# A change to a kernel

A Trainium2 kernel in Tile for eight cores. Each change is traced through the code before it is run; then its result is given, and at the end why.

## The inputs

From the reference program:

~~~python
kernel_name = 'mk_adj_resnorm_d2_adj_r2_b83687'
~~~

The reference program's inputs, by name, type and shape, before any split over the cores:

~~~text
x: bfloat16 [16, 512, 128]
adj: bfloat16 [16, 512, 512]
L0_gnn_w_se: bfloat16 [3, 128]
L0_gnn_b_se: bfloat16 [3]
L0_gnn_conv1_w: bfloat16 [128, 128, 1]
L0_gnn_bn1_g: bfloat16 [128]
L0_gnn_bn1_b: bfloat16 [128]
L0_gnn_bn1_m: bfloat16 [128]
L0_gnn_bn1_v: bfloat16 [128]
L0_gnn_conv2_w: bfloat16 [128, 128, 17]
L0_gnn_bn2_g: bfloat16 [128]
L0_gnn_bn2_b: bfloat16 [128]
L0_gnn_bn2_m: bfloat16 [128]
L0_gnn_bn2_v: bfloat16 [128]
L0_gnn_w_msg: bfloat16 [128, 128]
L0_gnn_b_msg: bfloat16 [128]
L0_gnn_w_ih: bfloat16 [384, 256]
L0_gnn_b_ih: bfloat16 [384]
L0_gnn_w_hh: bfloat16 [384, 128]
L0_gnn_b_hh: bfloat16 [384]
L1_gnn_W: bfloat16 [128, 128]
L1_gnn_bW: bfloat16 [128]
L1_gnn_wai: bfloat16 [1, 128]
L1_gnn_bai: bfloat16 [1]
L1_gnn_waj: bfloat16 [1, 128]
L1_gnn_baj: bfloat16 [1]
~~~

## The kernel

This version passes the check below.

~~~python
import concourse.tile as tile
from concourse import bass, mybir
from concourse.libnrt import ArmIdentity, fabric_of
AF = mybir.ActivationFunctionType
OP = mybir.AluOpType
ET = mybir.EngineType
BF = mybir.dt.bfloat16
I16 = mybir.dt.int16
F32 = mybir.dt.float32
F32R = mybir.dt.float32r
ALL = ("core_a", "core_b", "hbm")
NB, N, D, TAPS, PAD = 2, 512, 128, 17, 8
MASK_NEG, SINK_NEG = -9000000000000000.0, -1000000000.0
def input_shard_spec():
    return {"x": (ALL, None, None), "adj": (ALL, None, None)}
class Bank:
    def __init__(self, shape, dt, name):
        self.shape, self.dt, self.name = shape, dt, name
        self.users, self.ap, self.spare = 0, None, 0
class Step:
    def __init__(self, ways, reads, writes, bias, lag):
        self.tilt, self.hold, self.pick = 0, 0, -1
        self.ways, self.reads, self.writes, self.bias, self.lag = ways, reads, writes, bias, lag
        self.eng, self.cost, self.fn = ways[0]
        self.deps, self.succ = {}, []
        self.banks = [k for k in reads if isinstance(k, Bank)]
class Plan:
    LAT = {("PE", "PE"): 0, ("V", "V"): 127, ("A", "A"): 142, ("G", "G"): 98, ("G", "V"): 80, ("V", "G"): 190, ("V", "A"): 128,
           ("A", "V"): 152, ("A", "G"): 70, ("V", "PE"): 150, ("A", "PE"): 155}
    def __init__(self):
        self.steps, self.seen_w, self.seen_r, self.bias = [], {}, {}, 0
    def add(self, ways, reads=(), writes=(), lag=0):
        s = Step(ways, list(reads), list(writes), self.bias, lag)
        for k in s.reads:
            for w in self.seen_w.get(k, ()):
                s.deps[w] = True
        for k in s.writes:
            for r in self.seen_r.get(k, ()):
                s.deps[r] = True
            if isinstance(k, Bank):
                for w in self.seen_w.get(k, ()):
                    s.deps[w] = True
        for k in s.reads:
            self.seen_r.setdefault(k, []).append(s)
        for k in s.writes:
            if isinstance(k, Bank):
                self.seen_w[k] = [s]
                self.seen_r[k] = []
            else:
                self.seen_w.setdefault(k, []).append(s)
        for k in set(s.reads + s.writes):
            if isinstance(k, Bank):
                k.users += 1
        s.deps.pop(s, None)
        self.steps.append(s)
        return s
    def lat(self, a, b):
        return a.lag + self.LAT.get((a, b), 200 if a == "PE" else 170 if b == "PE" else 140)
    def order(self, arrivals, engine_free):
        steps = self.steps
        for s in steps:
            s.succ = []
        for s in steps:
            for d in s.deps:
                d.succ.append(s)
        for s in reversed(steps):
            s.rank = s.cost + max([s.lag + self.LAT.get((s.eng, t.eng), 150) + t.rank for t in s.succ], default=0)
        for s in steps:
            s.prio = s.rank + s.bias + s.tilt
            s.at = {}
            s.base = max([arrivals[k] for k in s.reads if k in arrivals], default=0)
            s.left = len(s.deps)
        left = {}
        for s in steps:
            for k in set(s.reads + s.writes):
                if isinstance(k, Bank):
                    left[k] = left.get(k, 0) + 1
        free_at, banks, where, ticks, reader = dict(engine_free), [0] * 8, {}, {}, {}
        todo = [s for s in steps if not s.left]
        out, end_all = [], 0
        while todo:
            best = None
            for s in todo:
                need = [k for k in s.writes if isinstance(k, Bank) and k not in where]
                t0 = 0
                if need:
                    ok = [b for b in banks if b is not None]
                    if len(ok) <= max(k.spare for k in need):
                        continue
                    t0 = min(ok)
                way = None
                for w in s.ways if s.pick < 0 else s.ways[s.pick:s.pick + 1]:
                    t = max(t0, s.base, s.at.get(w[0], 0), free_at[w[0]])
                    for k in s.banks:
                        if k in reader and reader[k][0] != w[0]:
                            t = max(t, reader[k][1] + 140)
                    if way is None or t + w[1] < way[0] + way[1][1]:
                        way = (t, w)
                key = (way[0] + s.hold, -s.prio)
                if best is None or key < best[0]:
                    best = (key, s, need, way)
            assert best, "no bank can be freed"
            _, s, need, (t, w) = best
            got = []
            for k in need:
                i = min((b, i) for i, b in enumerate(banks) if b is not None)[1]
                banks[i] = None
                where[k] = i
                got.append((k, i))
            cost = w[1]
            if w[0] == "PE":
                tick = int((t + 1906) // 3413)
                cost *= 1.0 if ticks.get(tick - 1, 0) > 1570 else 1.62
                ticks[tick] = ticks.get(tick, 0) + w[1]
            end = t + cost
            free_at[w[0]] = end
            for k in s.banks:
                if k not in reader or reader[k][1] < end:
                    reader[k] = (w[0], end)
            end_all = max(end_all, end)
            out.append((s, w, t, got))
            todo.remove(s)
            for u in s.succ:
                for x in u.ways:
                    u.at[x[0]] = max(u.at.get(x[0], 0), end + s.lag + self.LAT.get((w[0], x[0]), 200 if w[0] == "PE" else 170 if x[0] == "PE" else 140))
                u.left -= 1
                if not u.left:
                    todo.append(u)
            for k in set(s.reads + s.writes):
                if isinstance(k, Bank):
                    left[k] -= 1
                    if not left[k]:
                        banks[where[k]] = end + 190
        assert len(out) == len(steps), "unplaced steps"
        return end_all, out
    def emit(self, order, alloc):
        for s, w, t, got in order:
            for k, i in got:
                k.ap = alloc(k, i)
            w[2]()
GH = "nmpT{}"
YH = "n{}"
GATE = (0, 0)
ONE_S = (1, 1)
ADD_M = (1, 1)
HALF = (1, 1)
ON_PE = (0, 1)
BIAS_Z = (0, 1)
SPLIT_Y = (0, 0)
TILT = []
HOLD = []
PICK = []
GATHERS = [[(0, 4)], [(0, 2), (2, 4)]]
def kernel(tc, ins, outs):
    nc = tc.nc
    V, S, T, G = nc.vector, nc.scalar, nc.tensor, nc.gpsimd
    out = outs[0]
    PIECES = 3
    with tc.sbuf_pool(name="const", bufs=1) as cp, tc.psum_pool(name="banks", bufs=1) as pp:
        def const(shape, dt, name):
            return cp.tile(shape, dt, name=name)
        land = const([128, 8, NB, 512], BF, "land")
        with tc.collective(replica_groups=[list(range(8))], shared_outs=[land[:]], sems=PIECES) as cc, \
                tc.manual_schedule():
            body(tc, nc, V, S, T, G, ins, out, const, pp, land, cc)
def body(tc, nc, V, S, T, G, ins, out, const, pp, land, cc):
    idle = const([128, 512], BF, "idle")
    V.memset(idle[:], 0.0)
    ident = const([128, 128], BF, "ident")
    ones = const([128, 128], BF, "ones")
    V.memset(ones[:], 1.0)
    G.affine_select(out=ident[:], in_=ones[:], compare_op=OP.is_equal, fill=0.0, base=0,
                    pattern=[[-1, 128]], channel_multiplier=1)
    xN = const([128, NB, 4, D], BF, "xN")
    wse = const([3, D], BF, "wse")
    vB = const([4, D], BF, "vB")
    vD = const([4, D], BF, "vD")
    vC = const([9, D], BF, "vC")
    c1N = const([128, D], BF, "c1N")
    c2N = const([128, D * TAPS], BF, "c2N")
    adjN = const([128, NB, 4, N], BF, "adjN")
    wihN = const([128, 3, 2 * D], BF, "wihN")
    whhN = const([128, 3, D], BF, "whhN")
    wmN = const([128, D], BF, "wmN")
    WN = const([128, D], BF, "WN")
    bmrow = const([128, D], BF, "bmrow")
    bab = const([128, 2], BF, "bab")
    V.memset(bmrow[:], 0.0)
    V.memset(bab[:], 0.0)
    ld = nc.sync.dma_start
    bnv = ["bn1_v", "bn2_v", "bn1_g", "bn2_g", "bn1_m", "bn2_m", "bn1_b", "bn2_b"]
    def tokens(src):
        return src.rearrange("(h p k) d -> p h k d", h=2, k=2)
    def tiles(dst):
        return dst.rearrange("p (h k) d -> p h k d", h=2)
    def row(q, t, i, name):
        q(out=t[i:i + 1, :], in_=ins["L0_gnn_" + name][None, :])
    ld(out=tiles(xN[:, 0]), in_=tokens(ins["x"][0]))
    ld(out=wse[:], in_=ins["L0_gnn_w_se"][:, :])
    ld(out=tiles(xN[:, 1]), in_=tokens(ins["x"][1]))
    ld(out=tiles(adjN[:, 0]), in_=tokens(ins["adj"][0]))
    for i in range(3):
        row(ld, vB, i, bnv[i])
    row(G.dma_start, vB, 3, bnv[3])
    ld(out=c1N[:], in_=ins["L0_gnn_conv1_w"].rearrange("o i k -> o (i k)"))
    ld(out=c2N[:], in_=ins["L0_gnn_conv2_w"].rearrange("o i k -> o (i k)"))
    ld(out=wmN[:], in_=ins["L0_gnn_w_msg"][:, :])
    ld(out=bmrow[0:1], in_=ins["L0_gnn_b_msg"][None, :])
    ld(out=wihN[:], in_=ins["L0_gnn_w_ih"].rearrange("(g p) i -> p g i", p=128))
    ld(out=whhN[:], in_=ins["L0_gnn_w_hh"].rearrange("(g p) i -> p g i", p=128))
    ld(out=tiles(adjN[:, 1]), in_=tokens(ins["adj"][1]))
    ld(out=WN[:], in_=ins["L1_gnn_W"][:, :])
    for i in range(4):
        row(G.dma_start, vD, i, bnv[4 + i])
    nhalf = const([128, 4], F32, "nhalf")
    V.memset(nhalf[:], -0.5)
    warm = const([128, 4], F32, "warm")
    S.activation(warm[:], nhalf[:], AF.Exp)
    share = const([128, 128], BF, "share")
    V.memset(share[:], 1.0 / 128)
    root = const([128, 2], BF, "root")
    V.memset(root[0:64], 0.07177734375 / 64)
    V.memset(root[64:128], ((4e-5 * D) ** 0.5 - 0.07177734375) / 64)
    Wrep = const([128, 96], BF, "Wrep")
    V.memset(Wrep[:], 0.0)
    hpad = const([128, NB, 2, 266], BF, "hpad")
    V.memset(hpad[:, :, :, 0:4], 0.0)
    V.memset(hpad[:, :, :, 260:], 0.0)
    zS = [const([128, 4, 129], BF, f"zS{b}") for b in range(NB)]
    wide = [const([128, 4, N + 1], F32, f"wd{b}") for b in range(NB)]
    R = [const([96, 512], F32R, f"R{b}") for b in range(NB)]
    L = [const([96, 512], F32R, f"L{b}") for b in range(NB)]
    for b in range(NB):
        V.memset(zS[b][:, :, 128:129], 1.0)
        V.memset(wide[b][:, :, 512:513], -SINK_NEG)
        if not b:
            V.memset(R[b][32:64].bitcast(F32), -1.0)
            V.memset(L[b][0:32].bitcast(F32), -1.0)
    cen = const([128, 128], BF, "cen")
    cenm = const([128, 128], BF, "cenm")
    plan = Plan()
    def dcost(n, x=1.0):
        return 65 + n / 0.96 / x
    def acost(n, aps=0, sb=0):
        return (93 if sb else 51) + 0.833 * n + 93 * aps
    def dve(n, fn, r, w, x=1.0):
        plan.add([("V", dcost(n, x), fn)], r, w)
    def act(n, fn, r, w, aps=0, sb=0):
        plan.add([("A", acost(n, aps, sb), fn)], r, w)
    def pool(cost, fn, r, w, lag=0):
        plan.add([("G", cost, fn)], r, w, lag)
    def pe(n, fn, r, w):
        plan.add([("PE", 0.514 * n, fn)], r, w)
    def evac(n, dst, src, r, w, x=1.0):
        plan.add([("V", dcost(n, x), lambda: V.tensor_copy(dst, src())), ("A", acost(n), lambda: S.copy(dst, src()))], r, w)
    def either(n, fn, r, w, x=1.0):
        plan.add([("V", dcost(n, x), lambda: fn(V)), ("G", (2.2 if x > 1 else 2.4) * n + 30, lambda: fn(G))], r, w)
    def mm(bank, sub, lhsT, rhs, start, stop, n, r):
        pe(n, lambda: T.matmul(sub(bank.ap), lhsT=lhsT, rhs=rhs, start=start, stop=stop, skip_group_check=True),
           r, [bank])
    def load_vc():
        for k, (dst, src) in enumerate(((vC[0:3, :], ins["L0_gnn_b_ih"].rearrange("(g p) -> g p", p=128)),
                                        (vC[3:6, :], ins["L0_gnn_b_hh"].rearrange("(g p) -> g p", p=128)),
                                        (vC[6:7, :], ins["L1_gnn_wai"][:, :]), (vC[7:8, :], ins["L1_gnn_waj"][:, :]),
                                        (vC[8:9, :], ins["L1_gnn_bW"][None, :]), (bab[0:1, 0:1], ins["L1_gnn_bai"][None, :]),
                                        (bab[0:1, 1:2], ins["L1_gnn_baj"][None, :]))):
            pool(500, lambda dst=dst, src=src: G.dma_start(out=dst, in_=src), [], ["vC" if k < 5 else "bab"], 2000)
    def stay_warm():
        for k in range(4):
            p = Bank([128, 512], F32, f"warm{k}")
            p.spare = 2
            mm(p, whole, idle[:, 0:128], idle[:], True, True, 512, ["warm"])
    def warm_up():
        p = Bank([128, 512], F32, "warmps")
        for k in range(4):
            mm(p, whole, idle[:, 0:128], idle[:], True, True, 512, [])
    whole = lambda ap: ap[:]
    xT = [const([128, 512], BF, f"xT{b}") for b in range(NB)]
    msg = [const([128, 4, 128], BF, f"msg{b}") for b in range(NB)]
    wmT = const([128, 128], BF, "wmT")
    def tposes(bank, srcs, r, n=128, k=128):
        def go():
            for i, s in enumerate(srcs):
                T.transpose(bank.ap[:, i] if len(srcs) > 1 else bank.ap[:], s, ident[0:k, 0:k])
        pe(n * len(srcs), go, r, [bank])
    def x_front(b):
        p = Bank([128, 4, 128], BF, f"xTp{b}")
        tposes(p, [xN[:, b, j] for j in range(4)], [f"x{b}"])
        evac(512, xT[b][:], lambda: p.ap[:].rearrange("p j q -> p (j q)"), [p], [f"xT{b}"], 2)
    def wse_prep():
        p = Bank([128, 3], BF, "wsep")
        tposes(p, [wse[:]], ["wse"], 3, 3)
        dve(9, lambda: V.tensor_copy(Wrep[:].rearrange("c (k w) -> c k w", w=32)[:, :, 0:3],
                                     p.ap[:].unsqueeze(1).broadcast_to([128, 3, 3])), [p], ["Wrep"])
    def sim(b):
        p2 = Bank([96, 512], F32, f"SS{b}")
        if ONE_S[b]:
            p = p2
        else:
            p = Bank([64, 512], F32, f"S{b}")
            mm(p, whole, Wrep[:, 0:64], xT[b][:], True, True, 512, ["Wrep", f"xT{b}"])
        mm(p2, whole, Wrep[:], xT[b][:], True, True, 512, ["Wrep", f"xT{b}"])
        h = 0.5 ** 0.5
        act(512, lambda: S.activation(R[b][0:32], p.ap[0:32], AF.Square, scale=h), [p], [f"RL{b}"])
        act(512, lambda: S.activation(L[b][32:64], p.ap[32:64], AF.Square, scale=h), [p], [f"RL{b}"])
        evac(512, R[b][64:96], lambda: p2.ap[64:96], [p2], [f"RL{b}"])
        evac(512, L[b][64:96], lambda: p2.ap[64:96], [p2], [f"RL{b}"])
    def wm_prep():
        p = Bank([128, 128], BF, "wmp")
        tposes(p, [wmN[:]], ["wm"])
        evac(128, wmT[:], lambda: p.ap[:], [p], ["wmT"], 2)
    bmb = const([128, 128], BF, "bmb")
    def bm_prep():
        p = Bank([128, 128], F32, "bmp")
        mm(p, whole, ones[:], bmrow[:], True, True, 128, ["bm"])
        evac(128, bmb[:], lambda: p.ap[:], [p], ["bmb"])
    def message(b):
        p = Bank([128, 4, 128], F32, f"msgp{b}")
        def go():
            if not ADD_M[b]:
                T.matmul(p.ap[:], lhsT=ones[:], rhs=bmrow[:].unsqueeze(1).broadcast_to([128, 4, 128]),
                         start=True, stop=False, skip_group_check=True)
            for j in range(4):
                T.matmul(p.ap[:, j], lhsT=xT[b][:, 128 * j:128 * j + 128], rhs=wmT[:], start=(ADD_M[b] and j == 0),
                         stop=(j == 3), skip_group_check=True)
        if ADD_M[b]:
            pe(512, go, ["wmT", f"xT{b}"], [p])
            pre = const([128, 4, 128], BF, f"pre{b}")
            dve(512, lambda: V.tensor_tensor(pre[:], p.ap[:], bmb[:].unsqueeze(1).broadcast_to([128, 4, 128]), OP.add),
                [p, "bmb"], [f"pre{b}"])
            plan.add([("V", dcost(512, 4), lambda: V.tensor_scalar(msg[b][:], pre[:], 0.0, None, OP.max)),
                      ("A", acost(512, 0, 1), lambda: S.activation(msg[b][:], pre[:], AF.Relu))], [f"pre{b}"], [f"msg{b}"])
        else:
            pe(1044, go, ["bm", "wmT", f"xT{b}"], [p])
            plan.add([("A", acost(512), lambda: S.activation(msg[b][:], p.ap[:], AF.Relu)),
                      ("V", dcost(512), lambda: V.tensor_scalar(msg[b][:], p.ap[:], 0.0, None, OP.max))], [p], [f"msg{b}"])
    nmpT = [const([128, 512], BF, f"nmpT{b}") for b in range(NB)]
    def nmp(b):
        pn = Bank([128, 512], F32, f"pn{b}")
        for h in range(2):
            pa = Bank([128, 2, 4, 128], BF, f"pa{b}{h}")
            pa.spare = 3
            for i in range(2):
                def go(i=i, pa=pa, h=h):
                    for j in range(4):
                        T.transpose(pa.ap[:, i, j], adjN[:, b, j].rearrange("p (h q k) -> p h k q", h=2, k=2)[:, h, i],
                                    ident[:])
                pe(512, go, [f"adj{b}"], [pa])
            for i in range(2):
                jm = 2 * h + i
                p = Bank([128, 512], F32, f"pe{b}{jm}")
                p.spare = 1
                e = const([128, 512], BF, f"E{b}{jm}")
                a = const([128, 512], BF, f"A{b}{jm}")
                mm(p, whole, L[b][:, 128 * jm:128 * jm + 128], R[b][:], True, True, 512, [f"RL{b}"])
                act(512, lambda e=e, p=p: S.activation(e[:], p.ap[:], AF.Exp, scale=2.0), [p], [f"E{b}{jm}"])
                dve(512, lambda e=e, a=a, pa=pa, i=i: V.tensor_tensor(
                    a[:], e[:], pa.ap[:, i].rearrange("q j p -> q (j p)"), OP.mult), [f"E{b}{jm}", pa], [f"A{b}{jm}"], 2)
                mm(pn, whole, msg[b][:, jm], a[:], jm == 0, jm == 3, 512, [f"msg{b}", f"A{b}{jm}"])
        evac(512, nmpT[b][:], lambda: pn.ap[:], [pn], [f"nmpT{b}"])
    w1T = const([128, 128], BF, "w1T")
    w2T = const([128, TAPS, 128], BF, "w2T")
    sc = const([128, 2], F32, "sc")
    bi = const([128, 2], F32, "bi")
    tb = const([128, 2], F32, "tb")
    rs = const([128, 2], F32, "rs")
    rs2 = const([128, 2], F32, "rs2")
    cols = const([128, 4], F32, "cols")
    cold = const([128, 4], F32, "cold")
    dg2 = const([128, 128], BF, "dg2")
    def conv_prep():
        p = Bank([128, 4], BF, "vBp")
        tposes(p, [vB[:]], ["vB"], 4, 4)
        dve(8, lambda: V.tensor_copy(cols[:, 0:4], p.ap[:]), [p], ["cols"])
        dve(8, lambda: V.tensor_scalar(rs[:], cols[:, 0:2], 1e-5, None, OP.add), ["cols"], ["rs"])
        pool(664, lambda: G.tensor_tensor(rs2[:], rs[:], nhalf[:, 0:2], OP.pow), ["rs"], ["rs2"])
        dve(8, lambda: V.tensor_tensor(sc[:], cols[:, 2:4], rs2[:], OP.mult), ["rs2", "cols"], ["sc"])
        dve(128, lambda: V.tensor_scalar(dg2[:], ident[:], sc[:, 1:2], None, OP.mult), ["sc"], ["dg2"])
        pd = Bank([128, 4], BF, "vDp")
        tposes(pd, [vD[:]], ["vD"], 4, 4)
        dve(8, lambda: V.tensor_copy(cold[:], pd.ap[:]), [pd], ["cold"])
        dve(8, lambda: V.tensor_tensor(tb[:], cold[:, 0:2], sc[:], OP.mult), ["sc", "cold"], ["tb"])
        dve(8, lambda: V.tensor_tensor(bi[:], cold[:, 2:4], tb[:], OP.subtract), ["tb", "cold"], ["bi"])
        p1 = Bank([128, 128], BF, "w1p")
        tposes(p1, [c1N[:]], ["c1"])
        evac(128, w1T[:], lambda: p1.ap[:], [p1], ["w1T"], 2)
        c2v = c2N[:].rearrange("o (i k) -> o k i", k=TAPS)
        for k0 in range(0, TAPS, 4):
            kn = min(4, TAPS - k0)
            pw = Bank([128, 4, 128], F32, f"w2p{k0}")
            def go(p=pw, k0=k0, kn=kn):
                for k in range(kn):
                    T.matmul(p.ap[:, k], lhsT=c2v[:, k0 + k], rhs=dg2[:], start=(k == 0), stop=True,
                             skip_group_check=True)
            pe(128 * kn, go, ["c2", "dg2"], [pw])
            evac(128 * kn, w2T[:, k0:k0 + kn], lambda p=pw, kn=kn: p.ap[:, 0:kn], [pw], [f"w2T{k0 // 4}"])
        taps = w2T[:, 0:16].rearrange("i (a two) o -> i two a o", two=2)
        either(1024, lambda o: o.tensor_tensor(wsum[:], taps[:, 0], taps[:, 1], OP.add), [f"w2T{k}" for k in range(4)], ["wsum"], 2)
    xcT = [const([128, 512], BF, f"xcT{b}") for b in range(NB)]
    wsum = const([128, 8, 128], BF, "wsum")
    PARTS = [[(0, 256), (256, 512)] if HALF[b] else [(0, 512)] for b in range(NB)]
    def conv(b):
        p = Bank([128, 512], F32, f"c1{b}")
        mm(p, whole, w1T[:], xT[b][:], True, True, 512, ["w1T", f"xT{b}"])
        act(512, lambda: S.activation(hpad[:, b, :, 4:260].rearrange("c k (h p) -> c k h p", h=2),
                                      p.ap[:].rearrange("c (h k p) -> c k h p", h=2, k=2), AF.Relu,
                                      bias=bi[:, 0:1], scale=sc[:, 0:1]), [p, "bi", "sc"], [f"h{b}"], 2)
        ev, od = hpad[:, b, 0], hpad[:, b, 1]
        mix = const([128, 264], BF, f"mix{b}")
        either(264, lambda o: o.tensor_tensor(mix[:], od[:, 0:264], ev[:, 1:265], OP.add), [f"h{b}"], [f"mix{b}"], 2)
        pe_, po_ = Bank([128, 257], F32, f"ce{b}"), Bank([128, 256], F32, f"co{b}")
        for a in range(9):
            mm(pe_, whole, w2T[:, 2 * a], ev[:, a:a + 257], a == 0, a == 8, 257, [f"w2T{a // 2}", f"h{b}"])
        for a in range(8):
            mm(po_, whole, w2T[:, 2 * a + 1], od[:, a:a + 256], a == 0, a == 7, 256, [f"w2T{a // 2}", f"h{b}"])
        eS = const([128, 257], F32, f"eS{b}")
        evac(257, eS[:], lambda: pe_.ap[:], [pe_], [f"eS{b}"])
        ue, to = [const([128, 256], F32, f"{nm}{b}") for nm in ("ue", "to")]
        dve(256, lambda: V.tensor_tensor(to[:], po_.ap[:], eS[:, 1:257], OP.add), [po_, f"eS{b}"], [f"to{b}"])
        dve(256, lambda: V.tensor_tensor(ue[:], po_.ap[:], eS[:, 0:256], OP.add), [po_, f"eS{b}"], [f"ue{b}"])
        hp = lambda ap: ap.rearrange("d (h p) -> d h p", h=2)
        xk = xT[b][:].rearrange("d (h k p) -> d k h p", h=2, k=2)
        ck = xcT[b][:].rearrange("d (h k p) -> d k h p", h=2, k=2)
        ve, t2, vo = const([128, 256], BF, f"ve{b}"), const([128, 256], F32, f"t2{b}"), const([128, 256], BF, f"vo{b}")
        either(256, lambda o: o.tensor_tensor(t2[:].rearrange("d (h p) -> d h p", h=2), xk[:, 1], hp(to[:]), OP.subtract),
               [f"to{b}", f"xT{b}"], [f"t2{b}"])
        either(256, lambda o: o.tensor_tensor(hp(ve[:]), xk[:, 0], hp(ue[:]), OP.add), [f"ue{b}", f"xT{b}"], [f"ve{b}"])
        every = [f"xcT{b}{t}" for t in range(len(PARTS[b]))]
        plan.add([("V", dcost(256, 4) + 63, lambda: V.tensor_scalar(ck[:, 0], hp(ve[:]), bi[:, 1:2], 0.0, OP.add, OP.max)),
                  ("A", acost(256, 1, 1), lambda: S.activation(ck[:, 0], hp(ve[:]), AF.Relu, bias=bi[:, 1:2]))],
                 [f"ve{b}", "bi"], every)
        for t, (lo, hi) in enumerate(PARTS[b]):
            conv_part(b, t, lo // 2, hi // 2, mix, t2, vo, ck)
    def conv_part(b, t, lo, hi, mix, t2, vo, ck):
        n = hi - lo
        q = Bank([128, n], F32, f"cs{b}{t}")
        for a in range(9):
            lhsT, key = (wsum[:, a], "wsum") if a < 8 else (w2T[:, 16], "w2T4")
            mm(q, whole, lhsT, mix[:, a + lo:a + hi], a == 0, a == 8, n, [key, f"mix{b}"])
        dve(n + 64, lambda: V.scalar_tensor_tensor(vo[:, lo:hi], q.ap[:], bi[:, 1:2], t2[:, lo:hi], OP.add, OP.add),
            [q, "bi", f"t2{b}"], [f"vo{b}{t}"])
        dst = ck[:, 1, lo // 128:hi // 128]
        src = vo[:, lo:hi].rearrange("d (h p) -> d h p", p=128)
        plan.add([("V", dcost(n, 4), lambda: V.tensor_scalar(dst, src, 0.0, None, OP.max)),
                  ("A", acost(n, 0, 1), lambda: S.activation(dst, src, AF.Relu))], [f"vo{b}{t}"], [f"xcT{b}{t}"])
    wihT = const([128, 2, 3, 128], BF, "wihT")
    whhT = const([128, 3, 128], BF, "whhT")
    WT = const([128, 128], BF, "WT")
    vi8 = const([128, 1], BF, "vi8")
    vj8 = const([128, 128], BF, "vj8")
    vj2 = const([128, 128], BF, "vj2")
    C8 = const([128, 1], F32, "C8")
    bWb = const([128, 128], BF, "bWb")
    bWrep = const([128, 128], BF, "bWrep")
    Cc = const([128, 1], F32, "Cc")
    cab = const([128, 2], F32, "cab")
    brz0 = const([128, 2], F32, "brz0")
    brz = const([128, 2], F32, "brz")
    bn = const([128, 2], F32, "bn")
    cb = const([128, 9], BF, "cb")
    def gate_prep():
        for h in range(2):
            p = Bank([128, 3, 128], BF, f"wih{h}")
            tposes(p, [wihN[:, g, 128 * h:128 * h + 128] for g in range(3)], ["wih"])
            evac(384, wihT[:, h], lambda p=p: p.ap[:], [p], [f"wihT{h}"], 2)
        dve(128, lambda: V.tensor_scalar(whhN[:, 2], whhN[:, 2], 0.5, None, OP.mult), ["whh"], ["whhh"], 4)
        p2 = Bank([128, 3, 128], BF, "whhp")
        tposes(p2, [whhN[:, g] for g in range(3)], ["whh", "whhh"])
        evac(384, whhT[:], lambda: p2.ap[:], [p2], ["whhT"], 2)
        p3 = Bank([128, 9], BF, "vCp")
        tposes(p3, [vC[:]], ["vC"], 9, 9)
        dve(9, lambda: V.tensor_copy(cb[:], p3.ap[:]), [p3], ["cb"])
        dve(2, lambda: V.tensor_tensor(brz0[:], cb[:, 0:2], cb[:, 3:5], OP.add), ["cb"], ["brz0"])
        dve(2, lambda: V.tensor_scalar(brz[:], brz0[:], 0.5, None, OP.mult), ["brz0"], ["brz"])
        dve(2, lambda: V.tensor_scalar(bn[:, 1:2], cb[:, 5:6], 0.5, None, OP.mult), ["cb"], ["bn1"])
        dve(2, lambda: V.tensor_tensor(bn[:, 0:1], cb[:, 2:3], bn[:, 1:2], OP.add), ["cb", "bn1"], ["bn0"])
    def attn_prep():
        p = Bank([128, 128], F32, "WTp")
        mm(p, whole, WN[:], cen[:], True, True, 128, ["W", "cen"])
        evac(128, WT[:], lambda: p.ap[:], [p], ["WT"])
        p2 = Bank([128, 2], F32, "vvp")
        mm(p2, whole, WN[:], cb[:, 6:8], True, True, 10, ["W", "cb"])
        dve(1, lambda: V.tensor_scalar(vi8[:], p2.ap[:, 0:1], 0.8, None, OP.mult), [p2], ["vi8"])
        plan.add([("V", dcost(128), lambda: V.tensor_scalar(vj8[:], p2.ap[:, 1:2].broadcast_to([128, 128]), 0.8, None, OP.mult)),
                  ("A", acost(128), lambda: S.activation(vj8[:], p2.ap[:, 1:2].broadcast_to([128, 128]), AF.Copy, scale=0.8))],
                 [p2], ["vj8"])
        plan.add([("V", dcost(128), lambda: V.tensor_scalar(vj2[:], p2.ap[:, 1:2].broadcast_to([128, 128]), 0.2, None, OP.mult)),
                  ("A", acost(128), lambda: S.activation(vj2[:], p2.ap[:, 1:2].broadcast_to([128, 128]), AF.Copy, scale=0.2))],
                 [p2], ["vj2"])
        dve(128, lambda: V.tensor_copy(bWrep[:], cb[:, 8:9].broadcast_to([128, 128])), ["cb"], ["bWrep"])
        p3 = Bank([128, 136], F32, "bWp")
        def go():
            T.matmul(p3.ap[:, 0:128], lhsT=bWrep[:], rhs=cen[:], start=True, stop=True, skip_group_check=True)
            T.matmul(p3.ap[:, 128:130], lhsT=bWrep[:], rhs=cb[:, 6:8], start=False, stop=False, skip_group_check=True)
            T.matmul(p3.ap[:, 128:130], lhsT=ones[:], rhs=bab[:], start=False, stop=True, skip_group_check=True)
        pe(150, go, ["bWrep", "cb", "bab", "cen"], [p3])
        evac(128, bWb[:], lambda: p3.ap[:, 0:128], [p3], ["bWb"])
        dve(2, lambda: V.tensor_copy(cab[:], p3.ap[:, 128:130]), [p3], ["cab"])
        dve(1, lambda: V.tensor_tensor(Cc[:], cab[:, 0:1], cab[:, 1:2], OP.add), ["cab"], ["Cc"])
        dve(1, lambda: V.tensor_scalar(C8[:], Cc[:], 0.8, None, OP.mult), ["Cc"], ["C8"])
    x1T = [const([128, 512], BF, f"x1T{b}") for b in range(NB)]
    x1 = [const([128, 4, 128], BF, f"x1{b}") for b in range(NB)]
    SQ = float(D) ** 0.5
    def gru(b):
        tiles_ = [const([128, 512], BF, f"{nm}{b}") for nm in ("tr", "tz", "q", "zm", "w", "n", "e", "wq", "x3")]
        x3 = tiles_[-1]
        plan.add([("V", dcost(512, 4), lambda: V.tensor_scalar(x3[:], xT[b][:], 3.0, None, OP.mult)),
                  ("G", 1452, lambda: G.tensor_scalar(x3[:], xT[b][:], 3.0, None, OP.mult))], [f"xT{b}"], [f"x3{b}"])
        for t, (lo, hi) in enumerate(PARTS[b]):
            gru_part(b, t, lo, hi, *tiles_)
    def gru_part(b, u, lo, hi, tr, tz, q, zm, w, n, e, w0, x3):
        c, N_, B = slice(lo, hi), hi - lo, f"{b}{u}"
        for dst, name, g in ((tr, "r", 0), (tz, "z", 1)):
            p = Bank([128, N_], F32, f"{name}{B}")
            p.spare = 1
            mm(p, whole, wihT[:, 1, g], nmpT[b][:, c], True, False, N_, ["wihT1", f"nmpT{b}"])
            mm(p, whole, whhT[:, g], xT[b][:, c], False, False, N_, ["whhT", f"xT{b}"])
            mm(p, whole, wihT[:, 0, g], xcT[b][:, c], False, True, N_, ["wihT0", f"xcT{B}"])
            act(N_, lambda p=p, dst=dst, g=g: S.activation(dst[:, c], p.ap[:], AF.Tanh, scale=0.5, bias=brz[:, g:g + 1]),
                [p, "brz"], [f"t{name}{B}"], 1)
        pg = Bank([128, N_], F32, f"ghn{B}")
        pg.spare = 1
        mm(pg, whole, whhT[:, 2], xT[b][:, c], True, True, N_, ["whhT", f"xT{b}", GH.format(b)])
        dve(N_ + 64, lambda: V.scalar_tensor_tensor(q[:, c], pg.ap[:], bn[:, 1:2], tr[:, c], OP.add, OP.mult),
            [f"tr{B}", pg, "bn1"], [f"q{B}"])
        more = GATE[b]
        if not more:
            plan.add([("V", dcost(N_, 4), lambda: V.tensor_scalar(zm[:, c], tz[:, c], -1.0, None, OP.add)),
                      ("G", 2.9 * N_ + 20, lambda: G.tensor_scalar(zm[:, c], tz[:, c], -1.0, None, OP.add))], [f"tz{B}"], [f"zm{B}"])
            def wpool():
                G.tensor_tensor(w0[:, c], tz[:, c], xT[b][:, c], OP.mult)
                G.tensor_tensor(w[:, c], w0[:, c], x3[:, c], OP.add)
            plan.add([("V", dcost(N_ + 64), lambda: V.scalar_tensor_tensor(w[:, c], tz[:, c], 3.0, xT[b][:, c], OP.add, OP.mult)),
                      ("G", 4.4 * N_ + 100, wpool)], [f"tz{B}", f"xT{b}", f"x3{b}"], [f"wx{B}"])
            terms = [(w, f"wx{B}", cen), (e, f"e{B}", cenm)]
        else:
            plan.add([("V", dcost(N_, 2), lambda: V.tensor_tensor(w[:, c], tz[:, c], xT[b][:, c], OP.mult)),
                      ("G", 1107 * N_ / 512, lambda: G.tensor_tensor(w[:, c], tz[:, c], xT[b][:, c], OP.mult))],
                     [f"tz{B}", f"xT{b}"], [f"wx{B}"])
            zm, terms = tz, [(x3, f"x3{b}", cen), (w, f"wx{B}", cen), (n, f"n{B}", cen), (e, f"e{B}", cenm)]
        pi = Bank([128, N_], F32, f"gin{B}")
        pi.spare = 1
        mm(pi, whole, wihT[:, 1, 2], nmpT[b][:, c], True, False, N_, ["wihT1", f"nmpT{b}", GH.format(b)])
        mm(pi, whole, whhT[:, 2], xT[b][:, c], False, False, N_, ["whhT", f"xT{b}"])
        mm(pi, whole, wihT[:, 0, 2], xcT[b][:, c], False, False, N_, ["wihT0", f"xcT{B}"])
        mm(pi, whole, ident[:], q[:, c], False, True, N_, [f"q{B}"])
        act(N_, lambda: S.activation(n[:, c], pi.ap[:], AF.Tanh, bias=bn[:, 0:1]), [pi, "bn0"], [f"n{B}"], 1)
        either(N_, lambda o: o.tensor_tensor(e[:, c], zm[:, c], n[:, c], OP.mult), [f"tz{B}" if more else f"zm{B}", f"n{B}"], [f"e{B}"], 2)
        for h in range(lo // 256, hi // 256):
            K = f"{b}{h}"
            py = Bank([128, 2, 129], F32, f"y{K}")
            for k, (src, key, wt) in enumerate(terms):
                def go(src=src, wt=wt, k=k, py=py, h=h):
                    for i in range(2):
                        c0 = 256 * h + 128 * i
                        T.matmul(py.ap[:, i, 0:128], lhsT=src[:, c0:c0 + 128], rhs=wt[:], start=(i == 0 and k == 0),
                                 stop=(k == len(terms) - 1), skip_group_check=True)
                    if not k:
                        T.matmul(py.ap[:, :, 128], lhsT=ones[:], rhs=root[:], start=False, stop=True,
                                 skip_group_check=True)
                pe(256 if k else 300, go, [key, "cen", "cenm", YH.format(B)] if k < len(terms) - 1 else [key], [py])
            ss, r = [const([128, 2], F32, f"{nm}{K}") for nm in ("ss", "rb")]
            for i in range(2):
                junk = const([128, 129], BF, f"junk{K}{i}")
                act(129, lambda i=i, junk=junk, ss=ss, py=py: S.activation(junk[:], py.ap[:, i], AF.Square, scale=1 / SQ,
                                                                          accum_out=ss[:, i:i + 1]), [py], [f"ss{K}"], 1)
            pool(664, lambda r=r, ss=ss: G.tensor_tensor(r[:], ss[:], nhalf[:, 0:2], OP.pow), [f"ss{K}"], [f"rb{K}"])
            def onact(h=h, r=r, py=py):
                for i in range(2):
                    S.activation(x1[b][:, 2 * h + i], py.ap[:, i, 0:128], AF.Copy, scale=r[:, i:i + 1])
            plan.add([("V", dcost(256), lambda h=h, r=r, py=py: V.tensor_tensor(
                          x1[b][:, 2 * h:2 * h + 2], py.ap[:, :, 0:128], r[:].unsqueeze(2).broadcast_to([128, 2, 128]), OP.mult)),
                      ("A", 2 * acost(128, 1), onact)], [py, f"rb{K}"], [f"x1{K}"])
            pt = Bank([128, 2, 128], BF, f"x1Tp{K}")
            tposes(pt, [x1[b][:, 2 * h + i] for i in range(2)], [f"x1{K}"])
            evac(256, x1T[b][:, 256 * h:256 * h + 256], lambda pt=pt: pt.ap[:].rearrange("p a b -> p (a b)"), [pt],
                 [f"x1T{b}{h}"], 2)
    negm = [const([128, 4, N], BF, f"negm{b}") for b in range(NB)]
    yo = [land[:, 0, b].rearrange("p (j d) -> p j d", j=4) for b in range(NB)]
    def mask(b):
        for j in range(4):
            plan.add([("G", 1880, lambda j=j: G.tensor_scalar(negm[b][:, j], adjN[:, b, j], 0.0, MASK_NEG, OP.is_le, OP.mult)),
                      ("V", dcost(512, 4), lambda j=j: V.tensor_scalar(negm[b][:, j], adjN[:, b, j], 0.0, MASK_NEG,
                                                                       OP.is_le, OP.mult))], [f"adj{b}"], [f"ng{b}{j}"])
    def attn(b):
        vjx, vix, cx, kj, ki, kc = vj8, vi8, C8, "vj8", "vi8", "C8"
        X1T = [f"x1T{b}0", f"x1T{b}1"]
        def natural(sub, lhsT, r, start, stop):
            for h in range(2):
                mm(sub, lambda ap, h=h: ap[:, 256 * h:256 * h + 256], lhsT,
                   x1T[b][:, 256 * h:256 * h + 256].rearrange("d (k p) -> d p k", k=2), start and not h, stop, 256,
                   r + ([f"x1T{b}{h}"] if start else X1T))
        ajb = Bank([128, 512], F32, f"ajb{b}")
        natural(ajb, vjx[:], [kj], True, True)
        ajS = const([128, 512], BF, f"ajS{b}")
        evac(512, ajS[:], lambda: ajb.ap[:], [ajb], [f"ajS{b}"])
        ajL = const([128, 512], BF, f"ajL{b}")
        if not ON_PE[b]:
            plan.add([("V", dcost(512, 4), lambda: V.tensor_scalar(ajL[:], ajS[:], 0.25, None, OP.mult)),
                      ("A", acost(512, 0, 1), lambda: S.activation(ajL[:], ajS[:], AF.Copy, scale=0.25)),
                      ("G", 1452, lambda: G.tensor_scalar(ajL[:], ajS[:], 0.25, None, OP.mult))], [f"ajS{b}"], [f"ajL{b}"])
        pai = Bank([128, 4], F32, f"ai{b}")
        def go():
            for j in range(4):
                T.matmul(pai.ap[:, j:j + 1], lhsT=x1T[b][:, 128 * j:128 * j + 128], rhs=vix[:], start=(j == 0),
                         stop=(j == 3), skip_group_check=True)
        pe(200, go, [ki] + X1T, [pai])
        ai = const([128, 4], F32, f"aiS{b}")
        dve(66, lambda: V.tensor_scalar(ai[:], pai.ap[:], cx[:], None, OP.add), [pai, kc], [f"ai{b}"])
        for h in range(2):
            pz = Bank([128, 2, 128], F32, f"zz{b}{h}")
            def goz(pz=pz, h=h):
                for j in range(2):
                    c0 = 256 * h + 128 * j
                    T.matmul(pz.ap[:, j], lhsT=x1T[b][:, c0:c0 + 128], rhs=WT[:], start=(j == 0),
                             stop=(j == 1), skip_group_check=True)
                if BIAS_Z[b]:
                    T.matmul(pz.ap[:], lhsT=share[:], rhs=bWb[:].unsqueeze(1).broadcast_to([128, 2, 128]), start=False,
                             stop=True, skip_group_check=True)
            pe(512 if BIAS_Z[b] else 256, goz, ["WT", f"x1T{b}{h}"] + ["bWb"] * BIAS_Z[b], [pz])
            zd = zS[b][:, 2 * h:2 * h + 2, 0:128]
            if BIAS_Z[b]:
                evac(256, zd, lambda pz=pz: pz.ap[:], [pz], [f"zS{b}"])
            else:
                dve(256, lambda pz=pz, zd=zd: V.tensor_tensor(zd, pz.ap[:], bWb[:].unsqueeze(1).broadcast_to([128, 2, 128]), OP.add),
                    [pz, "bWb"], [f"zS{b}"])
        for h in range(2):
            K = f"{b}{h}"
            mx, den, ss, rb = [const([128, 2], F32, f"{nm}{K}") for nm in ("mx", "den", "ssb", "rrb")]
            ws, sk = wide[b][:, 2 * h:2 * h + 2], const([128, 2, 514], BF, f"pr{K}")
            for i in range(2):
                j = 2 * h + i
                rl = const([128, 512], BF, f"rl{K}{i}")
                plan.add([("V", dcost(512, 4) + 63, lambda rl=rl, j=j: V.tensor_scalar(rl[:], ajS[:], ai[:, j:j + 1], 0.0, OP.add, OP.max)),
                          ("A", acost(512, 1, 1), lambda rl=rl, j=j: S.activation(rl[:], ajS[:], AF.Relu, bias=ai[:, j:j + 1])),
                          ("G", 1961, lambda rl=rl, j=j: G.tensor_scalar(rl[:], ajS[:], ai[:, j:j + 1], 0.0, OP.add, OP.max))],
                         [f"ajS{b}", f"ai{b}"], [f"rl{K}{i}"])
                if ON_PE[b]:
                    pm = Bank([128, 512], F32, f"pm{K}{i}")
                    pm.spare = 1
                    mm(pm, whole, ident[:], negm[b][:, j], True, False, 512, [f"ng{b}{j}"] + X1T)
                    natural(pm, vj2[:], ["vj2"], False, True)
                    key, low = pm, lambda pm=pm: pm.ap[:]
                else:
                    nm = const([128, 512], BF, f"nm{K}{i}")
                    either(512, lambda o, nm=nm, j=j: o.tensor_tensor(nm[:], negm[b][:, j], ajL[:], OP.add),
                           [f"ng{b}{j}", f"ajL{b}"], [f"nm{K}{i}"], 2)
                    key, low = f"nm{K}{i}", lambda nm=nm: nm[:]
                dve(524, lambda i=i, ws=ws, mx=mx, rl=rl, low=low: V.tensor_tensor_reduce(
                    ws[:, i, 0:512], rl[:], low(), scale=-1.0, scalar=-SINK_NEG, op0=OP.add, op1=OP.min,
                    accum_out=mx[:, i:i + 1]), [f"rl{K}{i}", key], [f"mx{K}{i}", f"w{K}{i}"])
                act(512, lambda i=i, ws=ws, mx=mx, sk=sk: S.activation(sk[:, i, 0:513], ws[:, i], AF.Exp, scale=-1.0,
                                                                           bias=mx[:, i:i + 1]),
                    [f"w{K}{i}", f"mx{K}{i}"], [f"pr{K}{i}"], 1, 1)
            po = Bank([128, 2, 129], F32, f"po{K}")
            pt = Bank([128, 2, 4, 128], BF, f"pt{K}")
            y = const([128, 2, 129], F32, f"y2{K}")
            for i in range(2):
                def gop(pr=sk[:, i, 0:512], pt=pt, i=i):
                    for jm in range(4):
                        T.transpose(pt.ap[:, i, jm], pr.rearrange("p (h q k) -> p h k q", h=2, k=2)[:, jm // 2, jm % 2], ident[:])
                pe(512, gop, [f"pr{K}{i}"], [pt])
                pT = const([128, 4, 128], BF, f"pT{K}{i}")
                evac(512, pT[:], lambda pt=pt, i=i: pt.ap[:, i], [pt], [f"pT{K}{i}"], 2)
                def gov(pT=pT, po=po, i=i):
                    for jm in range(4):
                        T.matmul(po.ap[:, i], lhsT=pT[:, jm], rhs=zS[b][:, jm], start=(i == 0 and jm == 0),
                                 stop=(jm == 3), skip_group_check=True)
                pe(516, gov, [f"pT{K}{i}", f"zS{b}"], [po])
            dve(8, lambda den=den, po=po, sk=sk: V.tensor_tensor(den[:], po.ap[:, :, 128], sk[:, :, 512], OP.add),
                [po, f"pr{K}0", f"pr{K}1"], [f"den{K}"])
            dve(8, lambda den=den, y=y: V.tensor_scalar(y[:, :, 128], den[:], (1e-5 * D) ** 0.5, None, OP.mult),
                [f"den{K}"], [f"dd{K}"])
            if SPLIT_Y[b]:
                dx = const([128, 2, 128], F32, f"dx{K}")
                either(256, lambda o, dx=dx, den=den, h=h: o.tensor_tensor(
                    dx[:], x1[b][:, 2 * h:2 * h + 2], den[:].unsqueeze(2).broadcast_to([128, 2, 128]), OP.mult),
                    [f"den{K}", f"x1{K}"], [f"dx{K}"])
                dve(256, lambda y=y, dx=dx, po=po: V.tensor_tensor(y[:, :, 0:128], po.ap[:, :, 0:128], dx[:], OP.add),
                    [po, f"dx{K}"], [f"y2{K}0", f"y2{K}1"])
            for i in range(2):
                j = 2 * h + i
                if not SPLIT_Y[b]:
                    dve(190, lambda y=y, i=i, j=j, po=po, den=den: V.scalar_tensor_tensor(
                        y[:, i, 0:128], x1[b][:, j], den[:, i:i + 1], po.ap[:, i, 0:128], OP.mult, OP.add),
                        [po, f"den{K}", f"x1{K}"], [f"y2{K}{i}"])
                junk = const([128, 129], F32, f"junkb{K}{i}")
                plan.add([("A", acost(129, 1, 1), lambda y=y, i=i, ss=ss, junk=junk: S.activation(
                               junk[:], y[:, i], AF.Square, scale=1 / SQ, accum_out=ss[:, i:i + 1])),
                          ("V", dcost(137), lambda y=y, i=i, ss=ss, junk=junk: V.tensor_tensor_reduce(
                               junk[:], y[:, i], y[:, i], scale=1.0 / D, scalar=0.0, op0=OP.mult, op1=OP.add,
                               accum_out=ss[:, i:i + 1]))], [f"y2{K}{i}", f"dd{K}"], [f"ss2{K}"])
            pool(664, lambda ss=ss, rb=rb: G.tensor_tensor(rb[:], ss[:], nhalf[:, 0:2], OP.pow), [f"ss2{K}"], [f"rrb{K}"])
            def yact(y=y, rb=rb, h=h):
                for i in range(2):
                    S.activation(yo[b][:, 2 * h + i], y[:, i, 0:128], AF.Copy, scale=rb[:, i:i + 1])
            plan.add([(e, c, lambda y=y, rb=rb, h=h, o=o: o.tensor_tensor(
                yo[b][:, 2 * h:2 * h + 2], y[:, :, 0:128], rb[:].unsqueeze(2).broadcast_to([128, 2, 128]), OP.mult))
                for e, c, o in (("V", 337, V), ("G", 570, G))] + [("A", 2 * acost(128, 1, 1), yact)],
                [f"rrb{K}", f"y2{K}0", f"y2{K}1"], [f"yo{K}"])
        for n, (lo, hi) in enumerate(GATHERS[b]):
            pool(400, lambda n=n, lo=lo, hi=hi: gather(b, lo, hi, n + sum(len(g) for g in GATHERS[:b])),
                 [f"yo{b}{h}" for h in range(2) if lo <= 2 * h < hi], [f"sent{b}{n}"], 2500)
            plan.add([("Q", 728 * (hi - lo), lambda: None)], [f"sent{b}{n}"], [f"stored{b}{n}"])
    def gather(b, lo, hi, piece):
        src = yo[b][:, lo:hi].rearrange("p j d -> p (j d)")
        lnd = land[:, :, b, D * lo:D * hi]
        dst = out.rearrange("(r b) (h p k) d -> b h p r (k d)", b=NB, h=2, k=2)[b]
        fab = fabric_of("TRN2")
        everyone = [ArmIdentity(k, n=128) for k in range(128)]
        by_logical = {a.logical: a for a in everyone}
        sem = cc.sems[piece]
        for arm in tc.SwitchCoreId(engines=[ET.Pool, ET.SP], n=128):
            rank = arm.logical % 8
            base = arm.logical - rank
            r0 = by_logical[base].pa
            mask = lambda a: fab.get_dma_mask(a.pa.rid, int(a.pa.se_id), r0.rid, int(r0.se_id))
            if rank:
                cc.remote_dma(lnd[:, rank], src, remote_sem=sem, pid=r0.pnc,
                              routing_id=r0.rid, dma_engine_mask=mask(arm))
            else:
                inc = sum(bin(mask(by_logical[base + r])).count("1") for r in range(1, 8))
                cc.wait_entry_barrier(synchronizes=[])
                cc.wait_inc(sem, inc, acquire=[lnd[:, 1:]])
                for h in range(lo // 2, hi // 2):
                    nc.sync.dma_start(out=dst[h], in_=land[:, :, b, 256 * h:256 * h + 256])
    warm_up()
    plan.bias = -20000
    plan.add([("V", 541, lambda: V.memset(R[1][32:64].bitcast(F32), -1.0)),
              ("G", 600, lambda: G.memset(R[1][32:64].bitcast(F32), -1.0))], [], ["RL1"])
    plan.add([("V", 541, lambda: V.memset(L[1][0:32].bitcast(F32), -1.0)),
              ("G", 600, lambda: G.memset(L[1][0:32].bitcast(F32), -1.0))], [], ["RL1"])
    for o, src, x, op, r, w in ((cen, ident, -1.0 / 128, OP.add, [], "cen"), (cenm, cen, -1.0, OP.mult, ["cen"], "cenm")):
        plan.add([("V", 103, lambda o=o, src=src, x=x, op=op: V.tensor_scalar(o[:], src[:], x, None, op)),
                  ("G", 420, lambda o=o, src=src, x=x, op=op: G.tensor_scalar(o[:], src[:], x, None, op))], r, [w])
    plan.bias = 30000
    for b in range(NB):
        x_front(b)
    wse_prep()
    wm_prep()
    if any(ADD_M):
        bm_prep()
    conv_prep()
    load_vc()
    gate_prep()
    attn_prep()
    for b in range(NB):
        plan.bias = 30000 * (1 - b)
        sim(b)
        message(b)
        nmp(b)
        conv(b)
        gru(b)
        plan.bias = 0 * (1 - b)
        mask(b)
        attn(b)
    plan.bias = -90000
    stay_warm()
    arrivals = dict(x0=2400, wse=2400, x1=3150, adj0=4750, vB=4780, c1=4980, c2=6750, wm=6950, bm=6950, wih=7550, whh=8100, adj1=9650, W=9850, warm=2400, vD=6800, vC=9900)
    engine_free = dict(V=2050, A=1500, G=4150, PE=550, Q=0)
    for s, t, h, k in zip(plan.steps, TILT, HOLD, PICK):
        s.tilt, s.hold, s.pick = t, h, k
    plan.arrv, plan.efv = arrivals, engine_free
    best = plan.order(arrivals, engine_free)
    plan.emit(best[1], lambda k, i: pp.tile(k.shape, k.dt, name=k.name, tag=f"bank{i}"))
    return best
~~~

## The check

Each version is built for the chip and then run in the instruction-level simulator with its race detector on. The run must end, and the outputs must be finite and agree with the reference within bounds. A version can fail by a data race, a semaphore race, a deadlock, NaN or inf, wrong values, a read of memory that it has not written, or a refusal by the build. The simulator fills memory that was never written with NaN and refuses most reads of bytes that still belong to an earlier tile. Tile gives a tile its slot at its first write; tiles of one tag take their slots in the order in which the code first writes them, while other ready work may be reordered; a deadlock over slots is found when the kernel is built. The race detector takes semaphore waits and drains, with what follows from them, as order. Queue order serves between TensorE's matmuls and transposes, except in the row-tile case below; on another engine it does not order a compute instruction's write after an earlier compute instruction's read, whatever the distance. It also counts as data races, when nothing orders them, two engines on one PSUM bank and 32-partition quadrant, reads included; two matmuls from different row tiles of one tiling mode into one bank and quadrant; and two Pool instructions in which different Q7 cores both read or both write the same 16 partitions, the cores being counted from each operand's start partition. A wait on an engine's compute instruction covers its earlier compute instructions. Most reads of SBUF or PSUM bytes last written under another tensor's name are refused, padding included.

## Change 1, to the kernel above

~~~diff
--- before.py
+++ after.py
@@ -150,17 +150,17 @@
 TILT = []
 HOLD = []
 PICK = []
-GATHERS = [[(0, 4)], [(0, 2), (2, 4)]]
+GATHERS = [[(0, 2), (2, 4)], [(0, 2), (2, 4)]]
 def kernel(tc, ins, outs):
     nc = tc.nc
     V, S, T, G = nc.vector, nc.scalar, nc.tensor, nc.gpsimd
     out = outs[0]
-    PIECES = 3
+    PIECES = 4
     with tc.sbuf_pool(name="const", bufs=1) as cp, tc.psum_pool(name="banks", bufs=1) as pp:
         def const(shape, dt, name):
             return cp.tile(shape, dt, name=name)
         land = const([128, 8, NB, 512], BF, "land")
-        with tc.collective(replica_groups=[list(range(8))], shared_outs=[land[:]], sems=PIECES) as cc, \
+        with tc.collective(replica_groups=[list(range(8))], shared_outs=[land[:]], sems=2 * PIECES) as cc, \
                 tc.manual_schedule():
             body(tc, nc, V, S, T, G, ins, out, const, pp, land, cc)
 def body(tc, nc, V, S, T, G, ins, out, const, pp, land, cc):
@@ -700,8 +700,9 @@
                 [f"rrb{K}", f"y2{K}0", f"y2{K}1"], [f"yo{K}"])
         for n, (lo, hi) in enumerate(GATHERS[b]):
             pool(400, lambda n=n, lo=lo, hi=hi: gather(b, lo, hi, n + sum(len(g) for g in GATHERS[:b])),
-                 [f"yo{b}{h}" for h in range(2) if lo <= 2 * h < hi], [f"sent{b}{n}"], 2500)
-            plan.add([("Q", 728 * (hi - lo), lambda: None)], [f"sent{b}{n}"], [f"stored{b}{n}"])
+                 [f"yo{b}{h}" for h in range(2) if lo <= 2 * h < hi], [f"sent{b}{n}"], 2600)
+            plan.add([("Q", 637 * (hi - lo), lambda: None)], [f"sent{b}{n}"], [f"stored{b}{n}"])
+    sent = {}
     def gather(b, lo, hi, piece):
         src = yo[b][:, lo:hi].rearrange("p j d -> p (j d)")
         lnd = land[:, :, b, D * lo:D * hi]
@@ -716,14 +717,20 @@
             r0 = by_logical[base].pa
             mask = lambda a: fab.get_dma_mask(a.pa.rid, int(a.pa.se_id), r0.rid, int(r0.se_id))
             if rank:
-                cc.remote_dma(lnd[:, rank], src, remote_sem=sem, pid=r0.pnc,
+                cc.remote_dma(lnd[:, rank], src, remote_sem=sem, local_sem=cc.sems[4 + piece], pid=r0.pnc,
                               routing_id=r0.rid, dma_engine_mask=mask(arm))
+                sent.setdefault(rank, []).append((cc.sems[4 + piece], bin(mask(arm)).count("1"), src))
+                if len(sent[rank]) == 4:
+                    for done, n, read in sent[rank]:
+                        cc.wait_inc(done, n, acquire_for_writing=[read], block_collective=True)
             else:
                 inc = sum(bin(mask(by_logical[base + r])).count("1") for r in range(1, 8))
+                for h in range(lo // 2, hi // 2):
+                    nc.sync.dma_start(out=dst[h][:, 0], in_=land[:, 0, b, 256 * h:256 * h + 256])
                 cc.wait_entry_barrier(synchronizes=[])
                 cc.wait_inc(sem, inc, acquire=[lnd[:, 1:]])
                 for h in range(lo // 2, hi // 2):
-                    nc.sync.dma_start(out=dst[h], in_=land[:, :, b, 256 * h:256 * h + 256])
+                    nc.sync.dma_start(out=dst[h][:, 1:], in_=land[:, 1:, b, 256 * h:256 * h + 256])
     warm_up()
     plan.bias = -20000
     plan.add([("V", 541, lambda: V.memset(R[1][32:64].bitcast(F32), -1.0)),
~~~

### Trace

1. The hunks in order.
 - `GATHERS` for b=0 goes from one range (0,4) to (0,2),(2,4).
 - `PIECES` goes from 3 to 4, and the collective takes `sems=2 * PIECES`, which is 8.
 - The planner lag goes from 2500 to 2600 and the "Q" cost from 728 to 637 per tile. A Python dictionary `sent` is added in `body`.
 - On nonzero ranks, `remote_dma` gains `local_sem=cc.sems[4 + piece]`. An entry is appended to `sent[rank]`, and at length 4 there are four `wait_inc` calls with `acquire_for_writing` and `block_collective=True`.
 - On rank 0, the store is split: `land[:, 0]` goes out early, and `land[:, 1:]` goes out after the wait.

2. Piece numbers. `n + sum(len(g) for g in GATHERS[:b])` gives 0 and 1 for b=0, and 2+0 and 2+1 for b=1. The remote semaphores are therefore 0 to 3, and the local ones 4 to 7. Eight are allocated, so no index passes the end and no semaphore serves both roles. `PIECES` equals the literal 4 in `cc.sems[4 + piece]`.

3. Dependencies of the new b=0 pieces. The read list is `[f"yo{b}{h}" for h in range(2) if lo <= 2 * h < hi]`. For (0,2), h=0 gives 0<=0<2, so `yo00`. For (2,4), h=1 gives 2<=2<4, so `yo01`. Each piece follows the step that writes `yo[0][:, 2h:2h+2]`. The source is D*2 = 256 elements per partition, and `lnd` covers columns 0:256 or 256:512, so the shapes agree and the two landing areas are disjoint.

4. Planner numbers. The lag and the Q cost alter only the ordering made by `order`. Every data dependency stays in `deps`, and bank lifetimes are computed from the same user counts. The new "Q" step holds no bank and calls `lambda: None`. The change of order has no correctness edge to remove.

5. Rank 0's early store. Does it read `land[:, 0]` before it is written? `yo[b]` is the view `land[:, 0, b]` of the same tensor, written by VectorE, GpSimd or ScalarE in the `yo{K}` step, which is emitted before the gather. The sync-queue DMA reads the same named bytes, so its producer dependence is the tracked one. `land[:, 0]` is not a remote target: senders write `lnd[:, rank]` with rank 1 to 7. This closes.

6. Shapes of the stores. `dst` is `h p r (k d)`, so `dst[h][:, 0]` is [128, 256] and `land[:, 0, b, 256h:256h+256]` is [128, 256]. `dst[h][:, 1:]` is [128, 7, 256], and so is `land[:, 1:, b, ...]`. For (0,2) the loop runs h=0 only, and for (2,4) h=1 only. Every output row is written once, by the first store for r=0 and by the second for r=1 to 7. The two DRAM areas are disjoint.

7. Rank 0's waiting. `inc` sums the engine-mask bits of ranks 1 to 7, and every sender uses the same mask and `remote_sem=sem` for that piece. `acquire=[lnd[:, 1:]]` precedes the store of exactly those rows. Each piece has its own semaphore, so another piece cannot fill its count, which is the hazard the Trainium skill's "DMA: Bandwidth & Descriptors" page describes for two transfers in flight sharing one semaphore.

8. The sender's accounting, by hand. `for arm in tc.SwitchCoreId(engines=[ET.Pool, ET.SP], n=128)` is a Python loop over arms. The list `everyone` has 128 identities, and `by_logical[base]` with `base = arm.logical - rank` addresses groups of eight: 128/8 = 16 groups. `rank = arm.logical % 8`, so logicals 1, 9, 17, ..., 121 all have rank 1. Does `sent` separate them? Its key is `rank`, not `arm.logical`.

9. First trips with 128 arms. In the first gather emitted, say piece 0, the first rank-1 arm makes the list length 1, the second 2, the third 3 and the fourth 4. On the fourth, `len(sent[rank]) == 4` holds. That arm emits four waits, all on `cc.sems[4]`, although its core has so far issued only one transfer. The fifth arm makes 5 and the last makes 16.

10. A middle trip and the last. The second gather runs the lengths from 17 to 32, and the fourth gather ends at 64. Equality with 4 never recurs. So for each nonzero rank, 15 of the 16 arms contain no wait on any local semaphore, and one contains four waits on a semaphore incremented by a single transfer. The intended list of four pieces per core would need four entries made by the same arm.

11. Which arm do the eight cores of the run take? They form one group, and for each rank one arm is taken. The printed lines do not show the order in which arms are yielded. If the group is the first visited, its senders increment semaphores 4 to 7 and never wait. If it were the fourth, the core would stand at four waits whose sum one increment may not meet. If the loop yielded only eight arms, the lists would reach 4 on the fourth gather, with the right semaphores, and the scheme would close.

12. Consequence of unwaited increments. The source bytes `yo[b]` are not rewritten later, so no data write overtakes the DMA read. The increments themselves remain: nothing on the sender orders the `local_sem` update before the collective is left and its semaphores are handed back or cleared. Rank 0's wait is on the remote semaphore and does not cover the sender's local one. How the collective ends, and whether it closes unclaimed local semaphores, is not in the printed lines.

13. Forecast. Splitting the pieces, the early store, the shapes and the semaphore indices hold. The weak point is `sent` keyed by rank under `n=128`: on a first-visited group, local completions go unawaited, and the likeliest report is a semaphore race between those increments and the collective's end. A hang is possible only for the fourth group. If only eight arms are traced, the version passes, and the riskiest access, the DMA read of `yo`, is closed by the four `wait_inc` lines.

Verdict before the run: it fails with a semaphore race (chance of passing: 45 in 100).

### Result

The version failed with a semaphore race.

~~~text
concourse.bass_interp.WorkerRaceCondition: Worker process crashed during simulation: 4 (exit code 1), 6 (exit code 1), 7 (exit code 1), 8 (exit code 1)
Worker 4 raised bass_rust.SemaphoreRace: Pool (I-4931) clears semaphore 105:collective_4_88 from 16 to 0 but is not ordered after these increments of it, which may then land after it:
Pool (I-1426) (incremented it to 16)
(The other workers' errors are in this exception's `raised`, and on stderr.)
~~~

## Trying a fix

Steps 8 to 12 found it: `sent` is keyed by `rank` across 128 arms. On worker 4 nothing orders Pool I-4931, clearing semaphore 105 (likely `cc.sems[4]`), after Pool I-1426's increment to 16. Each sending arm needs its own four waits, so `arm.logical` must be the key.

~~~diff
--- before.py
+++ after.py
@@ -720,7 +720,7 @@
                 cc.remote_dma(lnd[:, rank], src, remote_sem=sem, local_sem=cc.sems[4 + piece], pid=r0.pnc,
                               routing_id=r0.rid, dma_engine_mask=mask(arm))
-                sent.setdefault(rank, []).append((cc.sems[4 + piece], bin(mask(arm)).count("1"), src))
-                if len(sent[rank]) == 4:
-                    for done, n, read in sent[rank]:
+                sent.setdefault(arm.logical, []).append((cc.sems[4 + piece], bin(mask(arm)).count("1"), src))
+                if len(sent[arm.logical]) == 4:
+                    for done, n, read in sent[arm.logical]:
                         cc.wait_inc(done, n, acquire_for_writing=[read], block_collective=True)
             else:
~~~

Each `arm.logical` gains one entry per gather, so every sending arm reaches four at the fourth and waits on semaphores 4 to 7 on Pool, before the clear. Rank 0 has no local count and is padded at the join. The risk is a count: the bits of `mask(arm)` must equal what the transfer adds to `local_sem`; a smaller sum would leave the race, a larger one would hang. No space is added. Chance of passing: 82 in 100.

The patched version passed the check.

The pass confirms that keying `sent` by `arm.logical` supplies the missing waits; the patched version was not run on a chip. This cures the fault: the waits are executed on Pool in each sending arm, and nothing of the change is given up. The pass does not show which semaphore is number 105, marked likely in the try. Announcing each count in the arm beside its own send would also do.

## Why change 1 failed

At the end of a Tile kernel every announced count is waited for, but a `local_sem` increment that nothing on its core's path announces or waits for has no wait to order the clear after it. Padding at the join is not a wait for the send. Before the change the sends passed no `local_sem`, so they had no local completion count to claim.

As far as the printed code shows, no data is at risk: `yo` is not rewritten after the sends. The semaphore is: by the message the increment may land after the clear, and it would then leave a count behind. No run on a chip is shown.

The trace in hindsight. Steps 8 to 10 decided it, and their recount holds: 15 of 16 arms per nonzero rank have no waits, and the lists end at 64.

Step 7 is unsupported in "every sender uses the same mask": `mask(arm)` is computed from each sender's own `a.pa`, no mask value is printed, and `inc` sums the seven senders' bits separately. Its conclusion stands.

Step 11 left open how many arms are traced. With eight, the two keys would behave alike, so the patched version's pass settles that more are. Its hang for the fourth group is a guess, not run. Step 12 left open how the collective ends; the message shows the clear.

To carry over. When code that is traced once per core arm keeps Python state to decide where waits are emitted, check that the key is unique per arm, and run the length test over all arms of the first gather.
